# A change to a kernel

A Trainium2 kernel in Tile for eight cores. Each change is traced through the code before it is run; then its result is given, and at the end why.

## The reference

~~~python
import numpy as np
import jax
import jax.numpy as jnp
def _softmax(x, axis=-1):
    return jax.nn.softmax(x, axis=axis)
def _gelu(x):
    return jax.nn.gelu(x, approximate=True)
def _silu(x):
    return jax.nn.silu(x)
def _sigmoid(x):
    return jax.nn.sigmoid(x)
def _layernorm(x, axis=-1, eps=1e-05):
    m = jnp.mean(x, axis=axis, keepdims=True)
    v = jnp.var(x, axis=axis, keepdims=True)
    return (x - m) / jnp.sqrt(v + eps)
def _scatter_add(tgt, idx, src, axis=0):
    return tgt.at[idx].add(src)
def _segment_sum(src, seg, n):
    return jax.ops.segment_sum(src, seg, n)
kernel_name = 'mk_macaron_d1_jaxref_r8_f296b4'
def setup_float32(seed: int=0):
    np.random.seed(seed)
    _w = jnp.asarray
    def _L0_attn_setup():
        import jax, jax.numpy as jnp
        import numpy as np
        B, S, D = (4, 512, 128)
        H, HD = (16, 64)
        EPS = 1e-06
        def _feature_map(t):
            return jax.nn.elu(t) + 1.0
        key = jax.random.key(0)
        ks = jax.random.split(key, 9)
        sd = 1.0 / np.sqrt(D)
        x = jax.random.normal(ks[0], (B, S, D), dtype=jnp.float32)
        wq = jax.random.normal(ks[1], (D, H, HD), dtype=jnp.float32) * sd
        bq = jnp.zeros((H, HD), dtype=jnp.float32)
        wk = jax.random.normal(ks[2], (D, H, HD), dtype=jnp.float32) * sd
        bk = jnp.zeros((H, HD), dtype=jnp.float32)
        wv = jax.random.normal(ks[3], (D, H, HD), dtype=jnp.float32) * sd
        bv = jnp.zeros((H, HD), dtype=jnp.float32)
        wo = jax.random.normal(ks[4], (H, HD, D), dtype=jnp.float32) * (1.0 / np.sqrt(H * HD))
        bo = jnp.zeros((D,), dtype=jnp.float32)
        return {'x': x, 'wq': wq, 'bq': bq, 'wk': wk, 'bk': bk, 'wv': wv, 'bv': bv, 'wo': wo, 'bo': bo}
    _L0_attn_in = _L0_attn_setup()
    def _L0_ffn_setup():
        import jax, jax.numpy as jnp
        import numpy as np
        TOP_K = 2
        TEMP = 0.9
        EPS = 1e-05
        B, S, D, F, E = (2, 256, 128, 512, 8)
        def _moe_forward(x, gate_w, gate_b, w1, b1, w2, b2, ln_g, ln_b):
            logits = (x @ gate_w + gate_b) / TEMP
            topk_vals, topk_idx = jax.lax.top_k(logits, TOP_K)
            keep = jax.nn.one_hot(topk_idx, E, dtype=jnp.bool_).any(-2)
            masked = jnp.where(keep, logits, -jnp.inf)
            gate_probs = jax.nn.softmax(masked, axis=-1)
            h = jnp.einsum('bsd,edf->bsef', x, w1) + b1
            h = jax.nn.gelu(h, approximate=False)
            expert_out = jnp.einsum('bsef,efd->bsed', h, w2) + b2
            out = jnp.einsum('bse,bsed->bsd', gate_probs, expert_out)
            mu = out.mean(-1, keepdims=True)
            var = out.var(-1, keepdims=True)
            out = (out - mu) / jnp.sqrt(var + EPS) * ln_g + ln_b
            return out
        key = jax.random.key(0)
        ks = jax.random.split(key, 4)
        scale_in = 1.0 / np.sqrt(D)
        scale_ff = 1.0 / np.sqrt(F)
        return {'x': jax.random.normal(ks[0], (B, S, D), jnp.float32), 'gate_w': jax.random.normal(ks[1], (D, E), jnp.float32) * scale_in, 'gate_b': jnp.zeros((E,), jnp.float32), 'w1': jax.random.normal(ks[2], (E, D, F), jnp.float32) * scale_in, 'b1': jnp.zeros((E, F), jnp.float32), 'w2': jax.random.normal(ks[3], (E, F, D), jnp.float32) * scale_ff, 'b2': jnp.zeros((E, D), jnp.float32), 'ln_g': jnp.ones((D,), jnp.float32), 'ln_b': jnp.zeros((D,), jnp.float32)}
    _L0_ffn_in = _L0_ffn_setup()
    _d = {'L0_attn_x': _L0_attn_in['x'], 'L0_attn_wq': _L0_attn_in['wq'], 'L0_attn_bq': _L0_attn_in['bq'], 'L0_attn_wk': _L0_attn_in['wk'], 'L0_attn_bk': _L0_attn_in['bk'], 'L0_attn_wv': _L0_attn_in['wv'], 'L0_attn_bv': _L0_attn_in['bv'], 'L0_attn_wo': _L0_attn_in['wo'], 'L0_attn_bo': _L0_attn_in['bo'], 'L0_ffn_gate_w': _L0_ffn_in['gate_w'], 'L0_ffn_gate_b': _L0_ffn_in['gate_b'], 'L0_ffn_w1': _L0_ffn_in['w1'], 'L0_ffn_b1': _L0_ffn_in['b1'], 'L0_ffn_w2': _L0_ffn_in['w2'], 'L0_ffn_b2': _L0_ffn_in['b2'], 'L0_ffn_ln_g': _L0_ffn_in['ln_g'], 'L0_ffn_ln_b': _L0_ffn_in['ln_b']}
    _x0 = _d['L0_attn_x']
    _d['L0_attn_x'] = jax.random.normal(jax.random.fold_in(jax.random.key(0), 1), (4, 512, 128), dtype=_x0.dtype)
    del _x0
    return _d
def reference_float32(L0_attn_x, L0_attn_wq, L0_attn_bq, L0_attn_wk, L0_attn_bk, L0_attn_wv, L0_attn_bv, L0_attn_wo, L0_attn_bo, L0_ffn_gate_w, L0_ffn_gate_b, L0_ffn_w1, L0_ffn_b1, L0_ffn_w2, L0_ffn_b2, L0_ffn_ln_g, L0_ffn_ln_b):
    def _L0_attn_ref(x, wq, bq, wk, bk, wv, bv, wo, bo):
        import jax, jax.numpy as jnp
        import numpy as np
        B, S, D = (4, 512, 128)
        H, HD = (16, 64)
        EPS = 1e-06
        def _feature_map(t):
            return jax.nn.elu(t) + 1.0
        q = jnp.einsum('nsf,fhd->nshd', x, wq) + bq
        k = jnp.einsum('nsf,fhd->nshd', x, wk) + bk
        v = jnp.einsum('nsf,fhd->nshd', x, wv) + bv
        qm = _feature_map(q)
        km = _feature_map(k)
        kv = jnp.einsum('nshd,nshm->nhmd', km, v)
        z = 1.0 / (jnp.einsum('nlhd,nhd->nlh', qm, jnp.sum(km, axis=1)) + EPS)
        y = jnp.einsum('nlhd,nhmd,nlh->nlhm', qm, kv, z)
        out = jnp.einsum('nlhm,hmf->nlf', y, wo) + bo
        return out
    def _L0_ffn_ref(x, gate_w, gate_b, w1, b1, w2, b2, ln_g, ln_b):
        import jax, jax.numpy as jnp
        import numpy as np
        TOP_K = 2
        TEMP = 0.9
        EPS = 1e-05
        B, S, D, F, E = (2, 256, 128, 512, 8)
        def _moe_forward(x, gate_w, gate_b, w1, b1, w2, b2, ln_g, ln_b):
            logits = (x @ gate_w + gate_b) / TEMP
            topk_vals, topk_idx = jax.lax.top_k(logits, TOP_K)
            keep = jax.nn.one_hot(topk_idx, E, dtype=jnp.bool_).any(-2)
            masked = jnp.where(keep, logits, -jnp.inf)
            gate_probs = jax.nn.softmax(masked, axis=-1)
            h = jnp.einsum('bsd,edf->bsef', x, w1) + b1
            h = jax.nn.gelu(h, approximate=False)
            expert_out = jnp.einsum('bsef,efd->bsed', h, w2) + b2
            out = jnp.einsum('bse,bsed->bsd', gate_probs, expert_out)
            mu = out.mean(-1, keepdims=True)
            var = out.var(-1, keepdims=True)
            out = (out - mu) / jnp.sqrt(var + EPS) * ln_g + ln_b
            return out
        return _moe_forward(x, gate_w, gate_b, w1, b1, w2, b2, ln_g, ln_b)
    x = L0_attn_x
    x = x + 0.5 * _L0_ffn_ref(_layernorm(x, axis=-1), L0_ffn_gate_w, L0_ffn_gate_b, L0_ffn_w1, L0_ffn_b1, L0_ffn_w2, L0_ffn_b2, L0_ffn_ln_g, L0_ffn_ln_b)
    x = x + _L0_attn_ref(_layernorm(x, axis=-1), L0_attn_wq, L0_attn_bq, L0_attn_wk, L0_attn_bk, L0_attn_wv, L0_attn_bv, L0_attn_wo, L0_attn_bo)
    x = x + 0.5 * _L0_ffn_ref(_layernorm(x, axis=-1), L0_ffn_gate_w, L0_ffn_gate_b, L0_ffn_w1, L0_ffn_b1, L0_ffn_w2, L0_ffn_b2, L0_ffn_ln_g, L0_ffn_ln_b)
    return x
_drawn_inputs = setup_float32
def setup_float32(seed=0):
    import zlib
    import numpy as np
    out = dict(_drawn_inputs(seed))
    spreads = {'L0_attn_bq': (0.0, 0.8),
     'L0_attn_bk': (0.0, 0.8),
     'L0_attn_bv': (0.0, 0.1),
     'L0_attn_bo': (0.0, 0.1),
     'L0_ffn_gate_b': (0.0, 0.1),
     'L0_ffn_b1': (0.0, 0.1),
     'L0_ffn_b2': (0.0, 0.1),
     'L0_ffn_ln_g': (1.0, 0.2),
     'L0_ffn_ln_b': (0.0, 0.1)}
    factors = {'L0_attn_wq': 2.949, 'L0_attn_wk': 2.846}
    for name, (base, spread) in spreads.items():
        noise = np.random.default_rng([zlib.crc32(name.encode()), seed]).standard_normal(out[name].shape)
        drawn = base * np.exp(spread * noise) if base else spread * noise
        out[name] = jnp.asarray(drawn.astype(out[name].dtype))
    for name, factor in factors.items():
        out[name] = (out[name] * factor).astype(out[name].dtype)
    return out
def setup_inputs():
    return {k: jnp.asarray(v).astype(jnp.bfloat16) for k, v in setup_float32(0).items()}
def reference(**inputs):
    out = reference_float32(**{k: v.astype(jnp.float32) for k, v in inputs.items()})
    return jax.tree.map(lambda v: v.astype(jnp.bfloat16), out)
~~~

## The kernel

This version passes the check below.

~~~python
import concourse.bass as bass
from concourse import mybir
from concourse.libnrt import get_dma_mask_from_physical, logical_to_physical_core_id
AF = mybir.ActivationFunctionType
OP = mybir.AluOpType
BF = mybir.dt.bfloat16
F32 = mybir.dt.float32
ET = mybir.EngineType
EPS_LN = 1e-5
EPS_Z = 1e-6
TEMP = 0.9
NE = 8
def input_shard_spec():
    return {"L0_attn_x": ("core_a", ("core_b", "hbm"), None), "L0_attn_wo": (("core_b", "hbm"), None, None)}
def _route(arm, rank):
    lg = arm.logical
    node = arm.node_id_4
    me = logical_to_physical_core_id(lg, node, trn_type="TRN2")
    dst = logical_to_physical_core_id(lg - lg % 8 + rank, node, trn_type="TRN2")
    mask = get_dma_mask_from_physical(me, dst)
    return dict(pid=dst % 8, routing_id=arm.pa.rid, dma_engine_mask=mask), bin(mask).count("1")
def kernel(tc, ins, outs):
    nc = tc.nc
    V, S, G, T = nc.vector, nc.scalar, nc.gpsimd, nc.tensor
    out = outs[0]
    ins = {k: v[tuple(slice(None) for _ in v.shape)] for k, v in ins.items()}
    nosync = mybir.DependencyInfo(mybir.DependencyClass.NoSync, mybir.DependencyReason.DATA)
    def behind(i, after):
        tc.add_manual_dep(i.ins, after.ins.name, nosync, reason="issue order")
    with (
        tc.sbuf_pool(name="const", bufs=1) as cp,
        tc.sbuf_pool(name="work", bufs=4) as wp,
        tc.sbuf_pool(name="small", bufs=6) as sp,
        tc.psum_pool(name="big", bufs=4) as pbig,
        tc.psum_pool(name="py", bufs=2) as py,
        tc.psum_pool(name="pf", bufs=1) as pf,
        tc.psum_pool(name="pm", bufs=1) as pm,
    ):
        def row_bc(ap, n, p=128):
            return ap.rearrange("(o d) -> o d", o=1).to_broadcast([p, n])
        def ctile(shape, dt, name):
            return cp.tile(shape, dt, name=name)
        x0 = ctile([128, 2, 128], BF, "x0")
        w1s = ctile([128, NE, 512], BF, "w1s")
        w1 = ctile([128, NE, 512], BF, "w1")
        w2 = ctile([128, NE, 4, 128], BF, "w2")
        gwb = ctile([128, 8], BF, "gwb")
        gbt = ctile([128, 8], BF, "gbt")
        b2sb = ctile([8, 128], BF, "b2sb")
        lng_b = ctile([128, 128], BF, "lng_b")
        lnb_b = ctile([128, 128], BF, "lnb_b")
        bo_b = ctile([128, 128], BF, "bo_b")
        bq_r = ctile([64, 128], BF, "bq_r")
        mone = ctile([128, 1], F32, "mone")
        bkv = ctile([128, 512], BF, "bkv")
        wk = ctile([128, 1024], BF, "wk")
        wv = ctile([128, 1024], BF, "wv")
        wq = ctile([128, 1024], BF, "wq")
        wo = ctile([128, 2, 128], BF, "wo")
        wtile = ctile([128, 512], BF, "wtile")
        idf = ctile([128, 128], F32, "idf")
        idb = ctile([128, 128], BF, "idb")
        mt = ctile([128, 128], BF, "mt")
        mhalf = ctile([128, 1], F32, "mhalf")
        xn = ctile([128, 4, 128], F32, "xn")
        ones = ctile([128, 128], BF, "ones")
        dum = ctile([128, 1], F32, "dum")
        gw = ctile([128, 8], F32, "gw")
        gp = ctile([128, 128], F32, "gp")
        lnb_h = ctile([128, 128], F32, "lnb_h")
        ind = ctile([64, 4, 128], BF, "ind")
        selz = ctile([16, 8, 2, 64], BF, "selz")
        ksb = ctile([128, 2, 8, 16], BF, "ksb")
        kvp = ctile([128, 2, 4, 136], BF, "kvp")
        kvr = ctile([128, 2, 4, 136], BF, "kvr")
        w2s = ctile([128, 2, 2, 128], BF, "w2s")
        gath = ctile([128, 2, 4, 256], BF, "gath")
        x1 = ctile([128, 2, 128], F32, "x1")
        x2 = ctile([128, 2, 128], F32, "x2")
        x1b = ctile([128, 2, 128], F32, "x1b")
        xo = ctile([128, 2, 128], BF, "xo")
        xaT = ctile([128, 2, 128], BF, "xaT")
        km = ctile([128, 2, 1024], BF, "km")
        vv = ctile([128, 2, 1024], BF, "vv")
        qm = ctile([128, 2, 8, 128], BF, "qm")
        qz = ctile([128, 2, 8, 128], BF, "qz")
        W2 = ctile([128, 2, 8, 128], BF, "W2")
        P = nc.sync
        late = [G.memset(bkv[:], 1.0), G.memset(bq_r[:], 1.0)]
        def ld_w1(e):
            P.dma_start(out=w1s[:, e:e + 2], in_=ins["L0_ffn_w1"][e:e + 2].rearrange("e d f -> d e f"))
        def ld_w2(e):
            P.dma_start(out=w2[:, e:e + 2], in_=ins["L0_ffn_w2"][e:e + 2].rearrange("e (p j) d -> p e j d", j=4))
        for b in range(2):
            (P, G)[b].dma_start(out=x0[:, b], in_=ins["L0_attn_x"][b].rearrange("(q t) d -> t q d", t=2))
        ld_w1(0)
        P.dma_start(out=w1[127:128], in_=ins["L0_ffn_b1"].rearrange("(o e) f -> o e f", o=1))
        ld_w1(2)
        ld_w2(0)
        ld_w1(4)
        ld_w2(2)
        ld_w1(6)
        ld_w2(4)
        P.dma_start(out=b2sb[:], in_=ins["L0_ffn_b2"])
        ld_w2(6)
        P.dma_start(out=lng_b[:], in_=row_bc(ins["L0_ffn_ln_g"], 128))
        P.dma_start(out=lnb_b[:], in_=row_bc(ins["L0_ffn_ln_b"], 128))
        P.dma_start(out=wk[:], in_=ins["L0_attn_wk"].rearrange("f h d -> f (h d)"))
        P.dma_start(out=bkv[0:33:32], in_=ins["L0_attn_bk"].rearrange("(a h) d -> a (h d)", a=2))
        P.dma_start(out=bkv[64:97:32], in_=ins["L0_attn_bv"].rearrange("(a h) d -> a (h d)", a=2))
        P.dma_start(out=wv[:], in_=ins["L0_attn_wv"].rearrange("f h d -> f (h d)"))
        P.dma_start(out=bo_b[:], in_=row_bc(ins["L0_attn_bo"], 128))
        P.dma_start(out=wq[:], in_=ins["L0_attn_wq"].rearrange("f h d -> f (h d)"))
        bq_f = ins["L0_attn_bq"].rearrange("(c t) d -> c (t d)", t=2)
        P.dma_start(out=bq_r[0:4, :], in_=bq_f[0:4])
        P.dma_start(out=bq_r[32:36, :], in_=bq_f[4:8])
        P.dma_start(out=wo[:], in_=ins["L0_attn_wo"].rearrange("(c t) m f -> (t m) c f", t=2))
        class Blk:
            pass
        last_pow = [None]
        def rstd(mv):
            ve = sp.tile([128, 1], F32, name="ve")
            V.tensor_scalar(ve[:], mv[:, 1:2], EPS_LN, None, op0=OP.add)
            r = sp.tile([128, 1], F32, name="rstd")
            last_pow[0] = G.tensor_tensor(r[:], ve[:], mhalf[:], op=OP.pow)
            return r
        def stats(xap):
            st = sp.tile([128, 6], F32, name="st")
            V.bn_stats(st[:], xap)
            mv = sp.tile([128, 2], F32, name="mv")
            V.bn_aggr(mv[:], st[:])
            return mv, rstd(mv)
        def prep(e, act):
            ps = pbig.tile([128, 512], F32, name="big")
            T.matmul(ps[:], mt[:], w1s[:, e, :], start=True, stop=True)
            if act:
                S.copy(w1[0:127, e], ps[0:127])
            else:
                V.tensor_copy(w1[0:127, e], ps[0:127])
        def normed(*a):
            run(normed_steps(*a))
        def normed_steps(k, i, xb, mv, r):
            V.tensor_scalar(xn[:, i, 0:127], xb[:, 0:127], mv[:, 0:1], r[:], op0=OP.subtract, op1=OP.mult)
            yield
            k.tp = pm.tile([128, 128], F32, name="m")
            T.transpose(k.tp[:], xn[:, i], idf[:])
            k.xT = wp.tile([128, 128], BF, name="xT")
            V.tensor_copy(k.xT[:], k.tp[:])
            k.xTf = wp.tile([128, 128], F32, name="xTf")
            S.copy(k.xTf[:], k.tp[:])
            yield
        def gates(k, pool, name):
            lg = pool.tile([128, 8], F32, name=name)
            T.matmul(lg[:], k.xTf[:], gw[:], start=True, stop=True)
            yield
            mx = sp.tile([128, 8], F32, name="mx")
            V.max(mx[:], lg[:])
            nb = sp.tile([128, 1], F32, name="nb")
            V.tensor_scalar(nb[:], mx[:, 0:1], mx[:, 1:2], -0.5 / TEMP, op0=OP.add, op1=OP.mult)
            kh = sp.tile([128, 8], F32, name="kh")
            V.tensor_scalar(kh[:], lg[:], mx[:, 1:2], 0.5, op0=OP.is_ge, op1=OP.mult)
            th = sp.tile([128, 8], F32, name="th")
            S.activation(th[:], lg[:], AF.Tanh, scale=1.0 / TEMP, bias=nb[:])
            yield
            k.p = sp.tile([128, 8], F32, name="p")
            V.scalar_tensor_tensor(k.p[:], th[:], 1.0, kh[:], op0=OP.add, op1=OP.mult)
            k.acc = wp.tile([128, 128], F32, name="acc")
            yield
        def gates2(ka, kb):
            bc = lambda ap: ap.to_broadcast([128, 2, 8])
            lg = pm.tile([128, 2, 8], F32, name="m")
            for i, k in enumerate((ka, kb)):
                T.matmul(lg[:, i], k.xTf[:], gw[:], start=True, stop=True, skip_group_check=True)
            u = sp.tile([128, 2, 8], F32, name="u2")
            V.tensor_copy(u[:], lg[:])
            yield
            mx = sp.tile([128, 2, 8], F32, name="mx2")
            for i in range(2):
                V.max(mx[:, i], u[:, i])
            t2 = sp.tile([128, 2, 8], F32, name="t2")
            V.tensor_tensor(t2[:], u[:], bc(mx[:, :, 1:2]), op=OP.subtract)
            t1 = sp.tile([128, 2, 8], F32, name="t1")
            V.tensor_tensor(t1[:], u[:], bc(mx[:, :, 0:1]), op=OP.subtract)
            w = sp.tile([128, 2, 8], F32, name="w2")
            V.tensor_tensor(w[:], t1[:], t2[:], op=OP.add)
            th = sp.tile([128, 2, 8], F32, name="th2")
            S.activation(th[:], w[:], AF.Tanh, scale=0.5 / TEMP)
            kh = sp.tile([128, 2, 8], F32, name="kh2")
            V.tensor_scalar(kh[:], t2[:], 0.0, 0.5, op0=OP.is_ge, op1=OP.mult)
            yield
            p = sp.tile([128, 2, 8], F32, name="p2")
            V.scalar_tensor_tensor(p[:], th[:], 1.0, kh[:], op0=OP.add, op1=OP.mult)
            for i, k in enumerate((ka, kb)):
                k.p = p[:, i]
                k.acc = wp.tile([128, 128], F32, name="acc")
            yield
        def up(k, e):
            k.h = getattr(k, "h", {})
            hps = pbig.tile([128, 4, 128], F32, name="big")
            for j in range(4):
                T.matmul(hps[:, j], w1[:, e, :].rearrange("d (p j) -> d j p", j=4)[:, j, :], k.xT[:], start=True, stop=True, skip_group_check=True)
            k.h[e] = wp.tile([128, 4, 128], BF, name="hT")
            return S.activation(k.h[e][:], hps[:], AF.Gelu)
        def dmm(k, e, big=False):
            y = pbig.tile([128, 128], F32, name="big") if big else py.tile([128, 128], F32, name="y")
            for j in range(4):
                T.matmul(y[:], k.h[e][:, j], w2[:, e, j], start=(j == 0), stop=(j == 3))
            return y
        def dacc(k, e, first, y):
            if first:
                V.tensor_scalar(k.acc[:], y[:], k.p[:, e:e + 1], None, op0=OP.mult)
            else:
                V.scalar_tensor_tensor(k.acc[:], y[:], k.p[:, e:e + 1], k.acc[:], op0=OP.mult, op1=OP.add)
        def down(k, e, first, big=False):
            dacc(k, e, first, dmm(k, e, big))
        def pT(k, pool=pm, name="m", act=False):
            ptp = pool.tile([8, 128], F32, name=name)
            T.transpose(ptp[:], k.p[:], idf[:])
            k.pT = sp.tile([8, 128], BF, name="pT")
            (S.copy if act else V.tensor_copy)(k.pT[:], ptp[:])
        def bmm(k):
            yb = pf.tile([128, 128], F32, name="f")
            T.matmul(yb[:], k.pT[:], b2sb[:], start=True, stop=True)
            return yb
        def bias2(k):
            V.tensor_tensor(k.acc[:], bmm(k)[:], k.acc[:], op=OP.add)
        def finish(k, xres, dst):
            xb2 = wp.tile([128, 128], F32, name="xb2")
            G.tensor_tensor(xb2[:], xres, lnb_h[:], op=OP.add)
            st = sp.tile([128, 6], F32, name="st")
            V.bn_stats(st[:], k.acc[:])
            yield
            mv = sp.tile([128, 2], F32, name="mv")
            V.bn_aggr(mv[:], st[:])
            yield
            r = rstd(mv)
            t = wp.tile([128, 128], F32, name="t")
            V.scalar_tensor_tensor(t[:], k.acc[:], mv[:, 0:1], gp[:], op0=OP.subtract, op1=OP.mult)
            yield
            V.scalar_tensor_tensor(dst, t[:], r[:], xb2[:], op0=OP.mult, op1=OP.add)
            yield
        def finish_off(k, xres, dst):
            xb2 = wp.tile([128, 128], F32, name="xb2")
            G.tensor_tensor(xb2[:], xres, lnb_h[:], op=OP.add)
            st = sp.tile([128, 6], F32, name="st")
            V.bn_stats(st[:], k.acc[:])
            yield
            mv = sp.tile([128, 2], F32, name="mv")
            V.bn_aggr(mv[:], st[:])
            yield
            r = rstd(mv)
            yield
            nmr = sp.tile([128, 1], F32, name="nmr")
            V.tensor_scalar(nmr[:], mv[:, 0:1], r[:], -1.0, op0=OP.mult, op1=OP.mult)
            t = wp.tile([128, 128], F32, name="t")
            S.activation(t[:], k.acc[:], AF.Identity, scale=r[:], bias=nmr[:])
            G.tensor_tensor(t[:], t[:], gp[:], op=OP.mult)
            G.tensor_tensor(dst, t[:], xb2[:], op=OP.add)
            yield
        def ln2(b):
            st = sp.tile([128, 6], F32, name="st")
            V.bn_stats(st[:], x1[:, b])
            G.tensor_tensor(x1b[:, b], x1[:, b], bo_b[:], op=OP.add)
            yield
            mv = sp.tile([128, 2], F32, name="mv")
            V.bn_aggr(mv[:], st[:])
            yield
            r = rstd(mv)
            yield
            xnb = wp.tile([128, 128], BF, name="xnb")
            V.tensor_scalar(xnb[:], x1[:, b], mv[:, 0:1], r[:], op0=OP.subtract, op1=OP.mult)
            yield
            tp = pm.tile([128, 128], BF, name="m")
            T.transpose(tp[:], xnb[:], idb[:])
            yield
            V.tensor_copy(xaT[:, b], tp[:])
            yield
        def chain1(k, b):
            yield from finish(k, x0[:, b], x1[:, b])
            yield from ln2(b)
        def exps(ps):
            e = wp.tile([128, 512], BF, name="e")
            S.activation(e[:], ps, AF.Exp, bias=mone[:])
            return e
        def phi(dst, ps, e):
            V.scalar_tensor_tensor(dst, e[:], 1.0, ps, op0=OP.min, op1=OP.max)
        def kvbias(gs):
            pss = []
            for g in gs:
                ps = pbig.tile([128, 512], F32, name="big")
                pss.append(ps)
                n = 2 if g < 2 else 1
                T.matmul(ps[:], ones[32 * g:32 * g + n, :], bkv[32 * g:32 * g + n, :], start=True, stop=False, tile_position=(32 * g, 0), skip_group_check=True)
            return pss
        def kvmain(b, gs, pss):
            for ps, g in zip(pss, gs):
                h = slice((g % 2) * 512, (g % 2) * 512 + 512)
                T.matmul(ps[:], xaT[:, b], (wk, wv)[g // 2][:, h], start=False, stop=True, skip_group_check=True)
        def qhalf(b, h):
            ps = pbig.tile([128, 4, 128], F32, name="big")
            T.matmul(ps[:], bq_r[32 * h:32 * h + 5, :], ind[32 * h:32 * h + 5], start=True, stop=False, tile_position=(32 * h, 0), skip_group_check=True)
            for c in range(4 * h, 4 * h + 4):
                T.matmul(ps[:, c % 4], wq[:, c * 128:(c + 1) * 128], xaT[:, b], start=False, stop=True, skip_group_check=True)
            return ps[:].rearrange("p c t -> p (c t)")
        def qdst(b, h):
            return qm[:, b, 4 * h:4 * h + 4].rearrange("p c t -> p (c t)")
        def half(h):
            return slice(512 * h, 512 * h + 512)
        def kvacc(b):
            for h in range(2):
                kvps = pbig.tile([128, 4, 64], F32, name="big") if b else py.tile([128, 4, 64], F32, name="y")
                for c in range(4 * h, 4 * h + 4):
                    for t in range(2):
                        s = slice(c * 128 + 64 * t, c * 128 + 64 * t + 64)
                        T.matmul(kvps[64 * t:64 * t + 64, c % 4], vv[:, b, s], km[:, b, s], start=True, stop=True, tile_position=(0, 64 * t), skip_group_check=True)
                S.copy(kvp[:, b, 2 * h:2 * h + 2, 0:128], kvps[:].rearrange("p (q c) d -> p q (c d)", q=2))
                yield
            ksp = pm.tile([128, 8], F32, name="m")
            for c in range(8):
                T.matmul(ksp[:, c:c + 1], km[:, b, c * 128:(c + 1) * 128], ones[:, 0:1], start=True, stop=True, skip_group_check=True)
            V.tensor_copy(kvp[:, b, :, 128:136], ksp[:].unsqueeze(1).to_broadcast([128, 4, 8]))
            yield
        def kvsend(cc, b):
            for arm in tc.SwitchCoreId([ET.Pool], n=256):
                rank = arm.logical % 8
                tot = 0
                for d in (1, 2, 3, 0):
                    q = (rank + d) % 4
                    rt, n = _route(arm, rank // 4 * 4 + q)
                    tot += n
                    cc.remote_dma(kvr[:, b, rank % 4], kvp[:, b, q], remote_sem=cc.sems[b], **rt)
                cc.wait_inc(cc.sems[b], tot, acquire=[kvr[:, b]])
        def ksums(b):
            for t in range(2):
                r = slice(64 * t, 64 * t + 64)
                with nc.allow_low_precision("bf16 matmul operand"):
                    V.tensor_reduce(ksb[r, b].rearrange("p c h -> p (c h)")[:, t:127 + t:18], kvr[r, b, :, 128:136].rearrange("p s c -> p c s"), axis=mybir.AxisListType.X, op=OP.add)
        def w2mm(b):
            w2p = py.tile([128, 2, 128], F32, name="y")
            for c in range(2):
                for s in range(4):
                    for t in range(2):
                        r = slice(64 * t, 64 * t + 64)
                        T.matmul(w2p[r, c], kvr[r, b, s, 64 * c:64 * c + 64], wo[r, c], start=(s == 0), stop=(s == 3), tile_position=(64 * t, 64 * t), skip_group_check=True)
            S.copy(w2s[:, b], w2p[:])
        def w2send(cc, b):
            for arm in tc.SwitchCoreId([ET.Pool], n=256):
                rank = arm.logical % 8
                tot = 0
                for d in (1, 2, 3, 0):
                    rt, n = _route(arm, rank // 4 * 4 + (rank + d) % 4)
                    tot += n
                    cc.remote_dma(W2[:, b, 2 * (rank % 4):2 * (rank % 4) + 2], w2s[:, b], remote_sem=cc.sems[4 + b], **rt)
                cc.wait_inc(cc.sems[4 + b], tot, acquire=[W2[:, b]])
        def zfac(b):
            den = pf.tile([128, 16], F32, name="f")
            for c in range(8):
                T.matmul(den[:], qm[:, b, c], ksb[:, b, c], start=(c == 0), stop=(c == 7))
            yield
            de = sp.tile([128, 16], F32, name="de")
            V.tensor_scalar(de[:], den[:], EPS_Z, None, op0=OP.add)
            z = sp.tile([128, 16], F32, name="z")
            V.reciprocal(z[:], de[:])
            zp = pf.tile([16, 128], F32, name="f")
            T.transpose(zp[:], z[:], idf[:])
            yield
            zT = sp.tile([16, 128], BF, name="zT")
            V.tensor_copy(zT[:], zp[:])
            yield
            zrs = []
            for h in range(2):
                zr = py.tile([128, 4, 128], F32, name="y") if b == 0 else pf.tile([128, 4, 128], F32, name="f") if h == 0 else pm.tile([128, 4, 128], F32, name="m")
                for c in range(4 * h, 4 * h + 4):
                    T.matmul(zr[:, c % 4], selz[:, c].rearrange("p t d -> p (t d)"), zT[:], start=True, stop=True, skip_group_check=True)
                zrs.append(zr)
            yield
            for h in range(2):
                V.tensor_tensor(qz[:, b, 4 * h:4 * h + 4], qm[:, b, 4 * h:4 * h + 4], zrs[h][:], op=OP.mult)
                yield
        def attn_mm(b):
            at = py.tile([128, 128], F32, name="y")
            for c in range(8):
                T.matmul(at[:], qz[:, b, c], W2[:, b, c], start=(c == 0), stop=(c == 7))
            return at
        def attn_add(b, at):
            V.tensor_tensor(x2[:, b], at[:], x1b[:, b], op=OP.add)
        def run(g):
            for _ in g:
                pass
        def fill(n, pool=None):
            ps = pm.tile([128, 512], F32, name="m") if pool == "m" else pf.tile([128, 512], F32, name="f")
            for _ in range(n):
                T.matmul(ps[:], wtile[:, 0:128], wtile[:], start=True, stop=True, skip_group_check=True)
        def step(g, n=1):
            for _ in range(n):
                next(g, None)
        with tc.manual_schedule(engines={ET.DVE, ET.Activation, ET.PE}):
            V.memset(idf[:], 0.0)
            i0 = G.affine_select(out=idf[:], in_=idf[:], pattern=[[-1, 128]], compare_op=OP.not_equal, fill=1.0, base=0, channel_multiplier=1)
            V.memset(wtile[:], 0.0)
            V.memset(dum[:], 0.0)
            S.activation(dum[:], dum[:], AF.Gelu)
            V.memset(mhalf[:], -0.5)
            V.memset(xn[:, :, 127:128], 1.0)
            V.memset(ones[:], 1.0)
            V.memset(gbt[:], 0.0)
            V.memset(mone[:], -1.0)
            V.tensor_copy(idb[:], idf[:])
            i1 = G.affine_select(out=mt[:], in_=idb[:], pattern=[[0, 128]], compare_op=OP.not_equal, fill=-1.0, base=-127, channel_multiplier=1)
            G.memset(mt[:, 127:128], 0.0)
            behind(G.dma_start(out=gwb[:], in_=ins["L0_ffn_gate_w"]), i0)
            behind(G.dma_start(out=gbt[127:128], in_=ins["L0_ffn_gate_b"].rearrange("(o e) -> o e", o=1)), i0)
            V.memset(gath[:], 0.0)
            with tc.collective(replica_groups=[list(range(8))], shared_outs=[kvr[:], W2[:], gath[:]], sems=6) as cc:
                fill(6)
                kA, kB = Blk(), Blk()
                mA, rA = stats(x0[:, 0])
                mB, rB = stats(x0[:, 1])
                for m in late:
                    behind(m, last_pow[0])
                behind(G.memset(selz[:], 1.0), last_pow[0])
                G.affine_select(out=selz[:], in_=selz[:], pattern=[[-2, 8], [-1, 2], [0, 64]], compare_op=OP.is_equal, fill=0.0, base=0, channel_multiplier=1)
                behind(G.memset(ksb[:], 0.0), last_pow[0])
                behind(G.memset(ind[:], 1.0), last_pow[0])
                for g in (0, 32):
                    G.affine_select(out=ind[g:g + 4], in_=ind[g:g + 4], pattern=[[-1, 4], [0, 128]], compare_op=OP.is_equal, fill=0.0, base=0, channel_multiplier=1)
                prep(0, True)
                prep(1, True)
                normed(kA, 0, x0[:, 0], mA, rA)
                prep(2, True)
                fill(2)
                normed(kB, 1, x0[:, 1], mB, rB)
                prep(3, False)
                fill(2)
                gps = pm.tile([128, 8], F32, name="m")
                T.matmul(gps[:], mt[:], gwb[:], start=True, stop=False)
                T.matmul(gps[:], idb[96:128], gbt[96:128], start=False, stop=True, tile_position=(96, 0))
                V.tensor_copy(gw[:], gps[:])
                gAB = gates2(kA, kB)
                chA, chB = chain1(kA, 0), chain1(kB, 1)
                seq = [(kA, 0), (kA, 1), (kB, 0)] + [(kA, e) for e in range(2, 8)] + [(kB, e) for e in range(1, 8)]
                def ffn(seq, hooks):
                    done = set()
                    LA = 2
                    for i in range(len(seq) + LA):
                        if i < len(seq):
                            up(*seq[i])
                        for f in hooks.get(i, ()):
                            f()
                        if i >= LA:
                            k, e = seq[i - LA]
                            down(k, e, id(k) not in done)
                            done.add(id(k))
                def consts():
                    V.tensor_scalar(gp[:], lng_b[:], 0.5, None, op0=OP.mult)
                    V.tensor_scalar(lnb_h[:], lnb_b[:], 0.5, None, op0=OP.mult)
                hooks = {}
                def hook(i, *fs):
                    hooks.setdefault(i, []).extend(fs)
                hook(0, lambda: step(gAB))
                hook(1, lambda: step(gAB), lambda: prep(4, False))
                hook(2, lambda: step(gAB), lambda: prep(5, True))
                hook(3, lambda: prep(6, False))
                hook(4, lambda: prep(7, True))
                hook(6, lambda: consts())
                hook(7, lambda: pT(kA), lambda: pT(kB))
                hook(8, lambda: bias2(kA))
                hook(10, lambda: bias2(kB))
                hook(11, lambda: step(chA))
                hook(12, lambda: step(chA, 2))
                hook(14, lambda: step(chA, 2))
                hook(15, lambda: step(chA, 2))
                hook(17, lambda: step(chA))
                kvA = []
                hook(17, lambda: kvA.extend(kvbias((0, 1))))
                ffn(seq, hooks)
                kvA += kvbias((2, 3))
                fill(1)
                step(chA)
                step(chB)
                step(chA)
                kvmain(0, (0, 1, 2, 3), kvA)
                eka = [exps(kvA[h][:]) for h in range(2)]
                for h in range(2):
                    S.copy(vv[:, 0, half(h)], kvA[2 + h][:])
                step(chB, 3)
                phi(km[:, 0, half(0)], kvA[0][:], eka[0])
                step(chB)
                phi(km[:, 0, half(1)], kvA[1][:], eka[1])
                step(chB, 2)
                fill(3)
                qa = [qhalf(0, 0)]
                ac = kvacc(0)
                step(ac, 3)
                kvsend(cc, 0)
                qa.append(qhalf(0, 1))
                eqa = [exps(q) for q in qa]
                fill(1)
                step(chB, 2)
                kb = kvbias((0, 1))
                step(chB)
                kvmain(1, (0, 1), kb)
                ekb = [exps(kb[h][:]) for h in range(2)]
                phi(qdst(0, 0), qa[0], eqa[0])
                vb = kvbias((2,))
                kvmain(1, (2,), vb)
                S.copy(vv[:, 1, half(0)], vb[0][:])
                w2mm(0)
                w2send(cc, 0)
                ksums(0)
                phi(qdst(0, 1), qa[1], eqa[1])
                zA = zfac(0)
                step(zA)
                vb = kvbias((3,))
                kvmain(1, (3,), vb)
                S.copy(vv[:, 1, half(1)], vb[0][:])
                phi(km[:, 1, half(0)], kb[0][:], ekb[0])
                step(zA)
                fill(1, "m")
                step(zA)
                phi(km[:, 1, half(1)], kb[1][:], ekb[1])
                step(zA)
                qb = [qhalf(1, 0)]
                eqb = [exps(qb[0])]
                step(zA)
                ac = kvacc(1)
                step(ac, 2)
                step(zA)
                step(ac)
                kvsend(cc, 1)
                fill(1)
                attn_add(0, attn_mm(0))
                qb.append(qhalf(1, 1))
                eqb.append(exps(qb[1]))
                S.activation(dum[:], dum[:], AF.Gelu)
                fill(2)
                kA, kB = Blk(), Blk()
                st = sp.tile([128, 6], F32, name="st")
                V.bn_stats(st[:], x2[:, 0])
                mA = sp.tile([128, 2], F32, name="mv")
                V.bn_aggr(mA[:], st[:])
                rA = rstd(mA)
                w2mm(1)
                w2send(cc, 1)
                nA = normed_steps(kA, 2, x2[:, 0], mA, rA)
                phi(qdst(1, 0), qb[0], eqb[0])
                ksums(1)
                step(nA)
                phi(qdst(1, 1), qb[1], eqb[1])
                step(nA)
                zB = zfac(1)
                step(zB)
                gA, gB = gates(kA, pbig, "big"), gates(kB, pm, "m")
                fA, fB = finish_off(kA, x2[:, 0], xo[:, 0]), finish(kB, x2[:, 1], xo[:, 1])
                def store(b):
                    for arm in tc.SwitchCoreId([ET.Pool], n=256):
                        rank = arm.logical % 8
                        rt, n = _route(arm, 0)
                        g = 64 * (rank % 2)
                        for t in range(2):
                            cc.remote_dma(gath[g:g + 64, b, rank // 2, 128 * t:128 * t + 128], xo[64 * t:64 * t + 64, b], remote_sem=cc.sems[2 + b], **rt)
                        if b == 1 and rank == 0:
                            tot = 0
                            me = logical_to_physical_core_id(arm.logical, arm.node_id_4, trn_type="TRN2")
                            for s in range(8):
                                src = logical_to_physical_core_id(arm.logical + s, arm.node_id_4, trn_type="TRN2")
                                tot += 2 * bin(get_dma_mask_from_physical(src, me)).count("1")
                            for i in range(2):
                                cc.wait_inc(cc.sems[2 + i], tot, acquire=[gath[:, i]])
                up(kA, 0)
                step(zB)
                up(kA, 1)
                step(gA)
                step(zB, 2)
                step(gA)
                up(kA, 2)
                step(zB)
                y0 = dmm(kA, 0)
                up(kA, 3)
                step(gA)
                step(zB)
                up(kA, 4)
                dacc(kA, 0, True, y0)
                up(kA, 5)
                attn_add(1, attn_mm(1))
                st = sp.tile([128, 6], F32, name="st")
                V.bn_stats(st[:], x2[:, 1])
                pT(kA, pbig, "big")
                mB = sp.tile([128, 2], F32, name="mv")
                V.bn_aggr(mB[:], st[:])
                rB = rstd(mB)
                down(kA, 1, False)
                up(kA, 6)
                y2 = dmm(kA, 2)
                up(kA, 7)
                bias2(kA)
                y3 = dmm(kA, 3, True)
                y4 = dmm(kA, 4)
                nB = normed_steps(kB, 3, x2[:, 1], mB, rB)
                step(nB)
                dacc(kA, 2, False, y2)
                dacc(kA, 3, False, y3)
                step(nB)
                dacc(kA, 4, False, y4)
                down(kA, 5, False)
                y6 = dmm(kA, 6, True)
                up(kB, 0)
                step(gB)
                dacc(kA, 6, False, y6)
                step(gB)
                up(kB, 1)
                down(kA, 7, False)
                up(kB, 2)
                run(gB)
                y0 = dmm(kB, 0)
                up(kB, 3)
                step(fA)
                dacc(kB, 0, True, y0)
                pT(kB, act=True)
                step(fA)
                down(kB, 1, False)
                up(kB, 4)
                step(fA)
                down(kB, 2, False)
                up(kB, 5)
                down(kB, 3, False)
                bias2(kB)
                step(fA)
                store(0)
                up(kB, 6)
                down(kB, 4, False)
                up(kB, 7)
                down(kB, 5, False)
                down(kB, 6, False, True)
                down(kB, 7, False, True)
                run(fB)
                store(1)
        o = out.rearrange("b (j p t) d -> b p j (t d)", j=2, t=2)
        for b in range(2):
            for a in range(2):
                (nc.sync, nc.scalar)[a].dma_start(out=o[2 * a + b], in_=gath[:, b, 2 * a:2 * a + 2])
~~~

## The check

Each version is built for the chip and then run in the instruction-level simulator with its race detector on. The run must end, and the outputs must be finite and agree with the reference within bounds. A version can fail by a data race, a semaphore race, a deadlock, NaN or inf, wrong values, a read of memory that it has not written, or a refusal by the build. The simulator fills memory that was never written with NaN and refuses most reads of bytes that still belong to an earlier tile. Tile gives a tile its slot at its first write; tiles of one tag take their slots in the order in which the code first writes them, while other ready work may be reordered; a deadlock over slots is found when the kernel is built.

## Change 1, to the kernel above

~~~diff
--- before.py
+++ after.py
@@ -74,7 +74,7 @@
         kvp = ctile([128, 2, 4, 136], BF, "kvp")
         kvr = ctile([128, 2, 4, 136], BF, "kvr")
         w2s = ctile([128, 2, 2, 128], BF, "w2s")
-        gath = ctile([128, 2, 4, 256], BF, "gath")
+        gath = nc.dram_tensor("gath", [2, 8, 128, 128], BF)[:, :, :, :]
         x1 = ctile([128, 2, 128], F32, "x1")
         x2 = ctile([128, 2, 128], F32, "x2")
         x1b = ctile([128, 2, 128], F32, "x1b")
@@ -85,14 +85,13 @@
         qm = ctile([128, 2, 8, 128], BF, "qm")
         qz = ctile([128, 2, 8, 128], BF, "qz")
         W2 = ctile([128, 2, 8, 128], BF, "W2")
+        late = [G.memset(bkv[:], 1.0), G.memset(bq_r[:], 1.0)]
         P = nc.sync
-        late = [G.memset(bkv[:], 1.0), G.memset(bq_r[:], 1.0)]
         def ld_w1(e):
             P.dma_start(out=w1s[:, e:e + 2], in_=ins["L0_ffn_w1"][e:e + 2].rearrange("e d f -> d e f"))
         def ld_w2(e):
             P.dma_start(out=w2[:, e:e + 2], in_=ins["L0_ffn_w2"][e:e + 2].rearrange("e (p j) d -> p e j d", j=4))
-        for b in range(2):
-            (P, G)[b].dma_start(out=x0[:, b], in_=ins["L0_attn_x"][b].rearrange("(q t) d -> t q d", t=2))
+        P.dma_start(out=x0[:], in_=ins["L0_attn_x"].rearrange("b p d -> p b d"))
         ld_w1(0)
         P.dma_start(out=w1[127:128], in_=ins["L0_ffn_b1"].rearrange("(o e) f -> o e f", o=1))
         ld_w1(2)
@@ -410,7 +409,6 @@
             G.memset(mt[:, 127:128], 0.0)
             behind(G.dma_start(out=gwb[:], in_=ins["L0_ffn_gate_w"]), i0)
             behind(G.dma_start(out=gbt[127:128], in_=ins["L0_ffn_gate_b"].rearrange("(o e) -> o e", o=1)), i0)
-            V.memset(gath[:], 0.0)
             with tc.collective(replica_groups=[list(range(8))], shared_outs=[kvr[:], W2[:], gath[:]], sems=6) as cc:
                 fill(6)
                 kA, kB = Blk(), Blk()
@@ -556,17 +554,15 @@
                     for arm in tc.SwitchCoreId([ET.Pool], n=256):
                         rank = arm.logical % 8
                         rt, n = _route(arm, 0)
-                        g = 64 * (rank % 2)
-                        for t in range(2):
-                            cc.remote_dma(gath[g:g + 64, b, rank // 2, 128 * t:128 * t + 128], xo[64 * t:64 * t + 64, b], remote_sem=cc.sems[2 + b], **rt)
+                        cc.remote_dma(gath[b, rank], xo[:, b], remote_sem=cc.sems[2 + b], **rt)
                         if b == 1 and rank == 0:
                             tot = 0
                             me = logical_to_physical_core_id(arm.logical, arm.node_id_4, trn_type="TRN2")
                             for s in range(8):
                                 src = logical_to_physical_core_id(arm.logical + s, arm.node_id_4, trn_type="TRN2")
-                                tot += 2 * bin(get_dma_mask_from_physical(src, me)).count("1")
+                                tot += bin(get_dma_mask_from_physical(src, me)).count("1")
                             for i in range(2):
-                                cc.wait_inc(cc.sems[2 + i], tot, acquire=[gath[:, i]])
+                                cc.wait_inc(cc.sems[2 + i], tot, acquire=[gath[i]])
                 up(kA, 0)
                 step(zB)
                 up(kA, 1)
@@ -635,7 +631,6 @@
                 down(kB, 7, False, True)
                 run(fB)
                 store(1)
-        o = out.rearrange("b (j p t) d -> b p j (t d)", j=2, t=2)
         for b in range(2):
             for a in range(2):
-                (nc.sync, nc.scalar)[a].dma_start(out=o[2 * a + b], in_=gath[:, b, 2 * a:2 * a + 2])
+                (nc.sync, nc.scalar)[a].dma_start(out=out[2 * a + b].rearrange("(q p) d -> q p d", q=4), in_=gath[b, 4 * a:4 * a + 4])
~~~

### Trace

1. The diff, in order.
- `gath` changes from an SBUF tile [128, 2, 4, 256] to a DRAM tensor [2, 8, 128, 128], indexed to an access pattern.
- `late` (two GpSimd memsets) moves above `P = nc.sync`.
- The `x0` load changes from two DMAs (sync, GpSimd) with tokens split by parity to one sync DMA in plain token order.
- `V.memset(gath[:], 0.0)` is removed.
- `store`: two remote DMAs per batch become one, the target becomes `gath[b, rank]`, the factor 2 leaves `tot`, and the acquire becomes `gath[i]`.
- The final copy drops `o` and writes `out[2 * a + b]` from `gath[b, 4 * a:4 * a + 4]`.

2. `late` and `P`. The memsets write `bkv` and `bq_r` and do not use `P`. They were traced before any GpSimd DMA in the old code too. Both are still placed behind `last_pow[0]`, and their later DMA writes follow in trace order. Nothing is affected.

3. The `x0` load. The input [4, 512, 128] is sharded with axis 0 over `core_a` (2) and axis 1 over `core_b` and `hbm` together (4), so each core has [2, 128, 128]. `"b p d -> p b d"` gives [128, 2, 128], the shape of `x0[:]`. The last dimension is contiguous, dim 0 is partitions, and there is no cast, so sync may issue it. Both batches are written before `stats(x0[:, 0])` and `stats(x0[:, 1])` read them.

4. Does any middle stage depend on the old token order? Before, partition 64t + q held token 2q + t; now partition p holds token p. The layer norms, gates and FFN act per token. `ksp` and `kvps` contract over all 128 tokens of the core, so the order drops out. `qm`, `zr` and `attn_mm` keep the token column, and `x1b` is added in the same order. The slices `64 * t` in `kvacc`, `ksums` and `w2mm` index head dimensions, not tokens. The new order therefore reaches `xo` unchanged: partition p is token p.

5. The output map. Rank r, with a = r // 4 and s = r % 4, holds tokens 128s to 128s + 127 of batches 2a and 2a + 1. This matches the old store: rank // 2 = 2a + j and p = 64(rank % 2) + q give token 256j + 128(rank % 2) + 2q + t, which is 128s + 2q + t. Now `gath[b, rank]` receives `xo[:, b]`, shape [128, 128] on both sides. The copy with a = 0 takes rows 0 to 3, and a = 1 takes 4 to 7, each [4, 128, 128]. `out[2a + b].rearrange("(q p) d -> q p d", q=4)` is also [4, 128, 128]. Rank 0 goes to tokens 0..127 of batch b, rank 5 to tokens 128..255 of batch 2 + b, and rank 7 to tokens 384..511 of batch 2 + b. The token order is right.

6. Is a remote DMA into DRAM legal? The source is SBUF, the destination is HBM, the dtype is the same, and the last dimension has unit step. The Trainium skill, in Debugging Trainium Hangs, speaks of a remote DMA into HBM and says that it counts as the semaphore write that ends it, so the target exists. How the builder shares a DRAM tensor in `shared_outs` is not printed. `gath[:]` on a four-dimensional pattern keeps all four dimensions.

7. Semaphore counts. For each b, every rank issues one DMA to rank 0 on `cc.sems[2 + b]`, adding the popcount of its mask. `tot` sums `bin(get_dma_mask_from_physical(src, me)).count("1")` once for s = 0..7. Before, two DMAs matched `2 * bin(...)`. `kvsend` and `w2send` count one mask per DMA in the same way. Semaphores 0 and 1, 2 and 3, and 4 and 5 serve different streams, and `tot` is the full sum for each semaphore, so no partial set can meet a wait. Rank 0 waits for both after its second send, when nothing it still owes is behind the wait.

8. Is there a race on rank 0? The old memset no longer writes `gath`, so no local write can meet an early remote one. The eight destinations `gath[b, rank]` are disjoint. The waits acquire `gath[0]` and `gath[1]`, which together cover every byte that the four final DMAs read. Those DMAs are traced after the collective and read the same tensor by the same name, so the acquire is the access for them to follow. The DMA page of the Trainium skill says that data has landed once the full increment has arrived. `xo[:, 0]` is written by `fA` before `store(0)`, and `xo[:, 1]` by `run(fB)` before `store(1)`.

9. What do ranks 1 to 7 read? `_route(arm, 0)` sends everything to rank 0, and the wait stands under `rank == 0`. On the other cores nothing writes their own `gath`; the removed memset used to. Their four final DMAs still copy it to their `out`. This is a read of never-written DRAM, so on those cores the source of the copies holds NaN. Does the check see it? The old code put zeros in those outs, which cannot agree with the reference, yet it passed. Only rank 0's result can therefore be the compared one. The copy is a plain DRAM-to-DRAM DMA with no arithmetic. Whether the simulator objects to unwritten DRAM in such a copy is not shown by the printed lines; the Trainium skill does not say. This stays open as the main risk.

10. The removed memset's other roles. It stood on the vector queue after `mt` was prepared, and no manual dependency names it. SBUF shrinks by 4 KiB per partition. `kvr` and `W2` are also shared without a memset, so a shared output needs no local first write. The removed GpSimd DMA of `x0` had no explicit wait attached.

11. Weighing. Layout, shapes, counts and acquires agree on rank 0, whose result is compared. The riskiest new access is the final read of `gath`: on rank 0 it is closed by `cc.wait_inc(cc.sems[2 + i], tot, acquire=[gath[i]])`. On ranks 1 to 7 the same read copies unwritten DRAM into outs that the old zeros show to be uncompared. If it is refused, the failure is an unwritten read, with NaN next. The forecast is a pass, with that doubt kept.

Verdict before the run: it passes the check (chance of passing: 62 in 100).

### Result

The version produced NaN or inf.

~~~text
concourse.bass_interp.WorkerFailure: Worker process crashed during simulation: 2 (exit code 1), 3 (exit code 1), 4 (exit code 1), 5 (exit code 1), 6 (exit code 1), 7 (exit code 1), 8 (exit code 1)
Worker 2 raised bass_rust.NonfiniteError: gath has 65536 nan elements, 100%
(The other workers' errors are in this exception's `raised`, and on stderr.)
~~~

## Trying a fix

Step 9 found it: seven workers, 2 to 8, match ranks 1 to 7, and worker 2's 65536 NaN elements are 4 × 128 × 128, one `gath[b, 4 * a:4 * a + 4]`. Every core needs finite bytes there before the collective, as the removed memset gave.

~~~diff
--- before.py
+++ after.py
@@ -410,4 +410,7 @@
             behind(G.dma_start(out=gwb[:], in_=ins["L0_ffn_gate_w"]), i0)
             behind(G.dma_start(out=gbt[127:128], in_=ins["L0_ffn_gate_b"].rearrange("(o e) -> o e", o=1)), i0)
+            for b in range(2):
+                for a in range(2):
+                    P.dma_start(out=gath[b, 4 * a:4 * a + 4].rearrange("r p d -> p r d"), in_=wtile[:].rearrange("p (r d) -> p r d", r=4))
             with tc.collective(replica_groups=[list(range(8))], shared_outs=[kvr[:], W2[:], gath[:]], sems=6) as cc:
                 fill(6)
~~~

Four sync DMAs copy the zeros of `wtile` over all 2 × 8 × 128 × 128 elements of `gath`, so the final copies on ranks 1 to 7 read zeros. Both sides are [128, 4, 128] and SBUF does not grow. The new risk is on rank 0: the zeros must land before any peer sends. They stand before `tc.collective`, where the old memset stood, so its entry should order them if it follows DRAM writes too. That favours a pass. Chance of passing: 82 in 100.

The patched version passed the check.

The pass confirms that zeros on ranks 1 to 7 cure the unwritten read, with the DRAM gather kept, though the patched version was not run on a chip. The race detector reported nothing between zeros and remote writes. "Every core needs finite bytes there before the collective" is too wide: rank 0's `gath` is filled by the eight ranks' sends, and on the other ranks, to which nothing is sent, the bytes need only be written before the final copies read them. The patch gives up the fill-free start; guarding the final copies by rank is another place to mend.

## Why change 1 failed

The message supplies the deciding rule: NaN in the source of a plain copy is an error even on a core whose result is not wanted. Before the change, `V.memset(gath[:], 0.0)` ran on every core and gave the final copies finite bytes wherever `_route(arm, 0)` delivers nothing.

On a chip only the checker objects: the other cores would copy leftover bytes into outputs that, by the old zeros passing, are not compared.

The trace in hindsight. Step 9 found the exact place: "Their four final DMAs still copy it to their `out`". It then asked only whether those outs are compared, and left open whether a DRAM-to-DRAM copy is checked. The stated check fills unwritten memory with NaN and lists NaN and unwritten reads as failures, with no exception for uncompared cores or plain copies; that was enough to forecast a failure. The patched version keeps the copies and gives them zeros to read.

Step 10 compared `gath` with `kvr` and `W2`, which have no memset. The comparison does not hold: in `kvsend` and `w2send` every rank receives, for each batch, one slice from each of the four ranks of its group, and these slices together cover all of both buffers, while `gath` is filled by the sends on one core only.

Step 7's remark that the wait comes when nothing is owed behind it is beside the point: `wait_inc` holds no engine by default.

To carry over. When a gather buffer filled on only one core loses its initial memset, check every read of it on the other cores, and either fill the buffer there before they run or guard those reads by rank; that their result is not compared does not excuse a read of NaN in the simulator.
